# A change to a kernel

A Trainium2 kernel in raw Bass. Each change is traced through the code before it is run; then its result is given, and at the end why.

## The inputs

From the reference program:

~~~python
kernel_name = 'mk_conv_seq_d2_conv_nhwc768_r4_295d19'
~~~

The reference program's inputs, by name, type and shape:

~~~text
x: float32 [1, 48, 48, 192]
L0_conv_qkv_w: float32 [192, 576]
L0_conv_qkv_b: float32 [576]
L0_conv_proj_w: float32 [192, 192]
L0_conv_proj_b: float32 [192]
L0_conv_rel_pos_h: float32 [95, 16]
L0_conv_rel_pos_w: float32 [95, 16]
L0_conv_ln1_g: float32 [192]
L0_conv_ln1_b: float32 [192]
L0_conv_ln2_g: float32 [192]
L0_conv_ln2_b: float32 [192]
L0_conv_mlp_w1: float32 [192, 768]
L0_conv_mlp_b1: float32 [768]
L0_conv_mlp_w2: float32 [768, 192]
L0_conv_mlp_b2: float32 [192]
L1_conv_g1: float32 [192]
L1_conv_be1: float32 [192]
L1_conv_g2: float32 [192]
L1_conv_be2: float32 [192]
L1_conv_w1: float32 [8, 24, 24, 2]
L1_conv_b1: float32 [8, 24, 2]
L1_conv_w2: float32 [8, 24, 24, 2]
L1_conv_b2: float32 [8, 24, 2]
L1_conv_fc1_w: float32 [192, 768]
L1_conv_fc1_b: float32 [768]
L1_conv_fc2_w: float32 [768, 192]
L1_conv_fc2_b: float32 [192]
~~~

## The kernel

This version passes the check below. Parts that the changes do not touch are left out, as marked.

~~~python
from contextlib import ExitStack
import concourse.bass as bass
from concourse import mybir
F32 = mybir.dt.float32
F16 = mybir.dt.float16
ALU = mybir.AluOpType
ACT = mybir.ActivationFunctionType
AX = mybir.AxisListType.X
ds = bass.ds
S = 48
N = S * S
C = 192
C2 = C // 2
NH = 12
HD = C // NH
SCALE = HD ** -0.5
T = 96
NT = N // T
CT = 4
NC = NT // CT
CW = CT * T
HID = 4 * C
HM = HID // 128
KT = N // 128
QW = 2 * CW
NQ = N // QW
STEPS = NQ * KT
GS = STEPS // NQ
MP = 5
MW = 464
# ... lines 31 to 37 stand in the diff
R3 = S // 3
NV = 9
QR = 3 * HD + 4 * R3
# ... lines 41 to 55 left out
def wait_used(eng, sem, count):
    if not (isinstance(count, int) and count <= 0):
        eng.wait_ge(sem, count)
def norm_chunk(dve, nc, src, stats, mv, rstd, dst, sem, n, dst_free, beside_root=lambda: None):
    dve.nop(nofuse=True)
    for t in range(CT):
        ins = nc.vector.bn_stats(stats[:, t, :], src[:, t, :])
# ... lines 63 to 66 left out
        ins = nc.vector.bn_aggr(mv[:, t, :], stats[:, t, :])
    ins.then_inc(sem["mean"], 1)
    dve.wait_ge(sem["mean"], n + 1)
    nc.vector.tensor_scalar(rstd[:, 0, :], mv[:, :, 1], EPS, None, ALU.add).then_inc(sem["var"], 1)
    beside_root()
    dve.wait_ge(sem["rstd"], n + 1)
    dst_free()
    for t in range(CT):
        ins = nc.vector.tensor_scalar(dst[:, t, :], src[:, t, :], mv[:, t, 0:1], rstd[:, 1, t:t + 1],
                                      ALU.subtract, ALU.mult)
    ins.then_inc(sem["out"], 1)
def norm_root(pool, nc, rstd, sem, n):
    pool.wait_ge(sem["var"], n + 1)
    nc.gpsimd.tensor_tensor(rstd[:, 1, :], rstd[:, 0, :], rstd[:, 2, :], ALU.pow).then_inc(sem["rstd"], 1)
def build(nc, d, out):
    ctx = ExitStack()
    with ctx:
        def sb(name, shape, dt=F32, where=ctx):
            return where.enter_context(nc.sbuf_tensor(name, shape, dt))
        def sem(name):
            return ctx.enter_context(nc.semaphore(name))
# ... lines 88 to 94 stand in the diff
        attn = sb("attn", [T, NT, C])
        v_all = sb("v_all", [128, NH, KT, HD])
        w_qkv = sb("w_qkv", [C2 + 1, 2, 3 * C])
        w_proj = sb("w_proj", [C2, 2, C])
        w_up = [sb("w_up0", [C2, 2, 2, HID], F16)]
        w_dn = [sb("w_dn0", [128, 2, HM, C], F16)]
        b_up = [sb(f"b_up{i}", [128, HM]) for i in range(2)]
        gain = [sb(f"gain{i}", [C2, 2]) for i in range(3)]
# ... lines 103 to 109 stand in the diff
        dft_h = sb("dft_h", [2 * S, 2, 2 * S])
        f_w = sb("f_w", [C2, 2, 2, 2, C2])
# ... lines 112 to 114 left out
        xin = sb("xin", [T, CT, C])
        xh2 = [sb(f"xh{i}", [T, CT, C]) for i in range(2)]
# ... lines 117 to 137 stand in the diff
            r3 = sb("r3", [T, NT, C], F32, r)
        qc, kc = (sb(n, [128, 2, N], F16) for n in ("qc", "kc"))
# ... lines 140 to 147 stand in the diff
            o_sb = sb("o_sb", [128, 2, CW], F32, r)
            w_up_f = [sb(f"w_up_f{i}", [C2, 2, HID], F32, r) for i in range(2)]
            w_dn_f = [sb(f"w_dn_f{i}", [128, HM, C], F32, r) for i in range(2)]
        with ExitStack() as r:
            hid_f = sb("hid_f", [128, HM, CW], F32, r)
# ... lines 153 to 170 left out
        ps = ctx.enter_context(nc.psum_tensor("ps", [128, 8, 512], F32))
        first_in = sem("first_in")
# ... lines 173 to 179 left out
        x_hi = sem("x_hi")
        x_lo = sem("x_lo")
# ... lines 182 to 189 stand in the diff
        ln1 = norm_sems("ln1")
        t1_ps = sem("t1_ps")
        xnt_ok = sem("xnt_ok")
        kq_ps = sem("kq_ps")
        kq_hi = sem("kq_hi")
        kq_lo = sem("kq_lo")
# ... lines 196 to 205 stand in the diff
        k_in = [sem("k_in0"), sem("k_in1")]
        qv_in = [sem("qv_in0"), sem("qv_in1")]
        wk_ok = sem("wk_ok")
        rel_pair = sem("rel_pair")
# ... lines 210 to 231 left out
        up0 = {k: sem(f"mlp0_{k}") for k in ("up_ps", "act", "hi", "lo", "dn_ps", "sum")}
        up1 = {k: sem(f"mlp1_{k}") for k in ("up_ps", "act", "hi", "lo", "dn_ps", "sum")}
# ... lines 234 to 260 left out
        y_out = sem("y_out")
        block = ctx.enter_context(nc.Block())
# ... lines 263 to 269 stand in the diff
        def load_consts(eng):
            load(eng, w_proj[:, :, :], d["L0_conv_proj_w"].rearrange("(k p) n -> p k n", p=C2))
            for i, bu in enumerate(("L0_conv_mlp_b1", "L1_conv_fc1_b")):
# ... lines 273 to 277 left out
            for i, nm in enumerate(("L0_conv_proj_b", "L0_conv_mlp_b2", "L1_conv_g1", "L1_conv_be1", "L1_conv_fc2_b")):
                load(eng, rows[:, i, :], d[nm].rearrange("(o c) -> o c", o=1).to_broadcast([T, C]))
# ... lines 280 to 284 left out
            for r in range(2):
                load(eng, f_b2[r * S:(r + 1) * S, :], d["f_b2"][r:r + 1, :].to_broadcast([S, C]))
# ... lines 287 to 292 left out
        def wait_consts(eng):
            eng.wait_ge(consts, ALL_CONSTS)
# ... lines 295 to 300 stand in the diff
                k = x // 6 * 5 + x % 6 + LEAD
                if x % 6 < 5:
                    if not (last and k // GU >= NQ - 1):
                        at[x].append(("max", k // GU + 1, k % GU))
                elif k % GU == GROUP_K and not (last and k // GU >= NQ):
                    at[x].append(("mt", k // GU, 0))
            for q in range(NQ):
                if not (first and q == 0):
                    at[2 * q * GS + 11].append(("out", q - 1, 0))
# ... lines 310 to 318 left out
        before = [("max", 0, k) for k in range(GU)] + [("max", 1, k) for k in range(LEAD)]
# ... lines 320 to 328 left out
        def ring_slot(n, p, u):
            if is_at(n, NH - 1) and flat(n)[u][:2] == ("out", 1):
# ... lines 331 to 333 left out
            return (p * STEPS + s) % 4
        RING = 3
# ... lines 336 to 352 stand in the diff
            first(w_qkv[0:C2, :, :], d["L0_conv_qkv_w"].rearrange("(k p) n -> p k n", p=C2))
            first(w_qkv[C2:C2 + 1, 1, :], d["L0_conv_qkv_b"])
# ... lines 355 to 361 stand in the diff
                if c + 3 < NC:
                    load_x(c + 3)
                sp.wait_ge(kq_lo, c * 4 + 4)
# ... lines 365 to 382 stand in the diff
                for r, part in enumerate((0, 0, 1)):
                    sp.dma_start(ka[r * HD:(r + 1) * HD, p, :],
# ... lines 385 to 402 stand in the diff
                b = (p + q) % 2
                sp.wait_ge(unit_ok, count)
                sp.dma_start(m_d[b].rearrange("(k t) -> k t", t=128), mneg[:, :]).then_inc(m_out, 16)
                sp.wait_ge(m_out, 16 * (n * NQ + q + 1))
                sp.dma_start(qv[QR:QR + 1, b, :, :],
                             m_d[b:b + 1, :].unsqueeze(1).to_broadcast([1, NV, QW])).then_inc(qv_in[b], 16)
            def period(n, p):
                last = is_at(n, NH - 1)
# ... lines 411 to 418 left out
                if not is_at(n, NH - 2):
# ... lines 420 to 422 left out
                m_through_dram(n + 1, 1 - p, 0, units_to(n, "mt", NQ))
# ... lines 424 to 438 stand in the diff
            load_qv(0, 0, 0)
            m_through_dram(0, 0, 0, before.index(("mt", 0, 0)) + 1)
            load_c(1, 1)
            for i, (up, dn) in enumerate((("L0_conv_mlp_w1", "L0_conv_mlp_w2"), ("L1_conv_fc1_w", "L1_conv_fc2_w"))):
# ... lines 443 to 447 left out
            rounds(sp, NH // 2 - 1, two_periods)
            period(NH - 2, 0)
            period(NH - 1, 1)
            def load_xr(c):
                wait_used(sp, xb_ok, c)
                sp.dma_start(xin[:, :, :], x_t[:, ds(c * CT, CT), :]).then_inc(xr_in, 16)
            u1_t = u1_d.rearrange("(t a) r k c -> (a r k) t c", a=2)
            u2_t = u2_d.rearrange("(t a) r k c -> (a r k) t c", a=2)
            def store_u1(c):
                sp.wait_ge(u_ok, c + 1)
                sp.dma_start(u1_t[:, ds(c * CT, CT), :], u_sb[:, :, :]).then_inc(u_out, 16)
# ... lines 459 to 466 left out
            sp.wait_ge(u_out, 16 * NC)
            def f_load(g):
                for r in range(2):
                    sp.dma_start(f_in[r * S:(r + 1) * S, g % 2, :, :],
                                 u1_d[:, r, ds(g * KG, KG), :]).then_inc(f_in_ok[g % 2], 16)
# ... lines 472 to 484 left out
            def load_u2(c):
                wait_used(sp, iw_ps, c)
                sp.dma_start(u_sb[:, :, :], u2_t[:, ds(c * CT, CT), :]).then_inc(u2_in, 16)
            def store_out(c):
                sp.wait_ge(up1["sum"], c + 1)
                sp.dma_start(out_t[:, ds(c * CT, CT), :], y_sb[:, :, :]).then_inc(y_out, 16)
# ... lines 491 to 497 left out
            store_out(NC - 1)
            sp.wait_ge(y_out, 16 * NC)
        @block.gpsimd
        def _(pool):
            nc.gpsimd.memset(rstd[:, 2, :], -0.5).then_inc(exponent, 1)
# ... lines 503 to 505 left out
                ins = nc.gpsimd.memset(xnt[i][C2:C2 + 1, :, :], 1.0)
# ... lines 507 to 516 stand in the diff
            def copy_v(n, p):
                nc.gpsimd.tensor_copy(v_ext[:, p, :, 0:HD],
                                      v_all[:, ds(n, 1), :, :].rearrange("p o j c -> p (o j) c")).then_inc(v_in, 1)
# ... lines 520 to 522 left out
            for w in w_up_f + w_dn_f:
                nc.gpsimd.tensor_scalar(w[:, :, :], w[:, :, :], WS, None, ALU.mult).then_inc(w_scaled, 1)
            pool.wait_ge(w_scaled, 4)
            for i in range(2):
                for f, hi in ((w_up_f[i], w_up[i][:, :, 0, :]), (w_dn_f[i], w_dn[i][:, 0, :, :])):
                    nc.gpsimd.tensor_copy(hi, f[:, :, :]).then_inc(w_hi, 1)
            pool.wait_ge(w_hi, 4)
            for i in range(2):
                for f, hi, lo in ((w_up_f[i], w_up[i][:, :, 0, :], w_up[i][:, :, 1, :]),
                                  (w_dn_f[i], w_dn[i][:, 0, :, :], w_dn[i][:, 1, :, :])):
                    nc.gpsimd.tensor_tensor(lo, f[:, :, :], hi, ALU.subtract).then_inc(w_pair, 1)
# ... lines 534 to 538 left out
            def lo_of_hidden(c, sems, tiles=range(HM)):
                for m in tiles:
                    pool.wait_ge(sems["hi"], c * HM + m + 1)
                    nc.gpsimd.tensor_tensor(hid[:, m, 1, :], hid_f[:, m, :], hid[:, m, 0, :],
                                            ALU.subtract).then_inc(sems["lo"], 1)
            def residual(c):
                pool.wait_ge(xr_in, 16 * (c + 1))
                wait_used(pool, x1_ok, c)
                nc.gpsimd.tensor_tensor(xb[:, :, :], xin[:, :, :],
                                        rows[:, 0:1, :].to_broadcast([T, CT, C]), ALU.add).then_inc(xb_ok, 1)
            def bias_into(c, row, norm, done):
                pool.wait_ge(norm["out"], c + 1)
                x1_c = x1[:, ds(c * CT, CT), :]
                nc.gpsimd.tensor_tensor(x1_c, x1_c, rows[:, row:row + 1, :].to_broadcast([T, CT, C]),
                                        ALU.add).then_inc(done, 1)
# ... lines 554 to 564 left out
            def skip(c):
                pool.wait_ge(h1_ok, c + 1)
                nc.gpsimd.tensor_tensor(r3[:, ds(c * CT, CT), :], h1[:, :, :], y_sb[:, :, :],
                                        ALU.add).then_inc(r3_ok, 1)
# ... lines 569 to 572 left out
            skip(NC - 1)
            def block1(c, more):
                lo_of_hidden(c, up1, range(POOL_TILES))
                if more:
                    norm_root(pool, nc, rstd, ln4, c + 1)
                    bias_into(c + 1, 4, ln4, x3b_ok)
            norm_root(pool, nc, rstd, ln4, 0)
            bias_into(0, 4, ln4, x3b_ok)
# ... lines 581 to 590 stand in the diff
            def in_key_order(x):
                return x.rearrange("p (j a b) -> p a j b", j=3, b=R3)
            def gain_bias(c):
                act.wait_ge(t1_ps, c + 1)
                wait_used(act, v_ps, c - 1)
                for k in range(2):
                    nc.scalar.activation(xnt[c % 2][0:C2, k, :], ps[0:C2, k, 0:CW], ACT.Identity,
                                         bias=shift[0][:, k:k + 1], scale=gain[0][:, k:k + 1])
                    nc.scalar.activation(in_key_order(xnk[c % 2][0:C2, k, :]),
                                         ps[0:C2, k, 0:CW].rearrange("p (a j b) -> p a j b", j=3, b=R3),
# ... lines 601 to 645 stand in the diff
            def attn_transposed(c, bank=4):
                act.wait_ge(at_ps, c + 1)
                wait_used(act, pr_ps, c)
                nc.scalar.activation(at_t[:, :, :], ps[0:C2, bank:bank + 2, 0:CW], ACT.Copy).then_inc(att_ok, 1)
            def norm_transposed(c, i, ps_sem, done, bank=4):
                act.wait_ge(ps_sem, c + 1)
                wait_used(act, x_lo, c + i * NC)
                for k in range(2):
                    nc.scalar.activation(xnt_f[:, k, :], ps[0:C2, bank + k, 0:CW], ACT.Identity,
                                         bias=shift[1 + i][:, k:k + 1], scale=gain[1 + i][:, k:k + 1])\
                      .then_inc(done, 1)
                act.wait_ge(done, 2 * c + 2)
                nc.scalar.activation(chunk_of(xnt_all, c)[:, :, 0, :], xnt_f[:, :, :], ACT.Copy).then_inc(x_hi, 1)
# ... lines 659 to 678 left out
            def out_group(n, p, q):
                par = (NQ * p + q) % 2
# ... lines 681 to 687 left out
                nc.scalar.activation(o_sb[:, par, :], ps[:, 7, 0:CW], ACT.Copy).then_inc(o_ok, 1)
            wait_consts(act)
            nc.scalar.activation(f_wn[:, :, :], f_w[:, 0, :, 1, :], ACT.Copy, scale=-1.0).then_inc(fw_neg, 1)
# ... lines 691 to 698 left out
            def gelus(c, i, sems, between):
                wait_used(act, sems["lo"], c * HM)
                def hi(m):
                    act.wait_ge(sems["act"], c * HM + m + 1)
                    nc.scalar.activation(hid[:, m, 0, :], hid_f[:, m, :], ACT.Copy).then_inc(sems["hi"], 1)
                for m in range(HM):
# ... lines 705 to 707 left out
                    nc.scalar.activation(hid_f[:, m, :], ps[:, m % 2, 0:CW], ACT.Gelu,
                                         bias=b_up[i][:, m:m + 1], scale=1 / WS).then_inc(sems["act"], 1)
# ... lines 710 to 714 left out
            def spectrum(c):
                act.wait_ge(fw_ps, c + 1)
                wait_used(act, u_out, 16 * c)
                nc.scalar.activation(u_sb[:, :, :].rearrange("p (a b) c -> p a (b c)", a=2),
                                     ps[0:4 * KF, 6:8, 0:2 * C], ACT.Copy).then_inc(u_ok, 1)
# ... lines 720 to 731 left out
            def f_transformed(g):
                act.wait_ge(fh_ps, g + 1)
                wait_used(act, f1_ps, g)
                nc.scalar.activation(f_x[:, :, :, :, :].rearrange("p a k r h -> p a (k r h)"),
                                     ps[0:C2, 0:2, 0:KG * 2 * S], ACT.Copy).then_inc(fx_ok, 1)
            def f_inverse(g):
# ... lines 738 to 741 left out
                nc.scalar.activation(f_u[:, 4, :], ps[0:2 * S, 6, 0:C], ACT.Copy).then_inc(fu_ok, 1)
# ... lines 743 to 765 left out
        def _(pe):
            def mm(o, l, r, start=True, stop=True):
                return nc.tensor.matmul(o, l, r, start=start, stop=stop)
# ... lines 769 to 774 left out
            pe.wait_ge(first_in, FIRST)
            def transpose_chunk(c):
                pe.wait_ge(ln1["out"], c + 1)
# ... lines 778 to 782 left out
            for c in range(NC):
# ... lines 784 to 786 left out
                for i in range(4):
                    wait_used(pe, kq_lo, 4 * (c - 1) + i + 1)
                    col = (C if i < 2 else 0) + (i % 2) * C2
                    xn = (xnk if i < 2 else xnt)[c % 2]
                    mm(ps[0:C2, 2 + i, 0:CW], w_qkv[0:C2, 0, col:col + C2], xn[0:C2, 0, :], stop=False)
                    mm(ps[0:C2, 2 + i, 0:CW], w_qkv[:, 1, col:col + C2], xn[:, 1, :],
# ... lines 793 to 795 left out
                for j in range(3):
                    o = ps[:, 6 + j // 2, (j % 2) * C:(j % 2 + 1) * C]
# ... lines 798 to 837 stand in the diff
                other = group // NQ % 2 if group > 0 else 0
                hp, q = (p + other) % 2, group % NQ
                if kind == "max" and q == 0 and k == 0:
                    pe.wait_ge(c_in[hp], 128 * (heads_like(n, p) + 1 + (p if other else 0)))
                if not (isinstance(count, int) and count < RING):
                    ends = is_at(n, NH - 1) and kind == "out" and group > 0
                    pe.wait_ge(unit_ok, count - (0 if ends else RING - 1))
                if kind == "max":
                    qt, w = q * GT + k // MP, k % MP * MW
                    end = min(w + MW, N)
# ... lines 848 to 860 left out
            def attn_transposed(c, bank=4):
                pe.wait_ge(at_ok, c + 1)
                wait_used(pe, xn2_ok, 2 * c)
                transposes(at_c, bank).then_inc(at_ps, 1)
# ... lines 865 to 871 left out
            def norm_transposed(c, norm, done, bank=4):
                pe.wait_ge(norm["out"], c + 1)
                transposes(xh2[0], bank).then_inc(done, 1)
            def heads_like(n, p):
                return half[0] if half[0] is not None else n // 2
            half = [None]
            for u, unit in enumerate(before):
# ... lines 879 to 882 left out
            def scores(n, p, s, j):
                k0, q = (s % GS) * 128, s // GS
                if j == 0 and (s >= 2 or not is_at(n, 0)):
# ... lines 886 to 892 stand in the diff
                    ins.then_inc(s_ps, 1)
            def values(n, p, s):
# ... lines 895 to 898 left out
                for e in range(2):
                    for j in range(2):
                        r = 32 * (2 * e + j)
                        ins = nc.tensor.matmul(ps[r:r + 32, 7, 0:CW], v_ext[:, p, (s + e) % GS, :],
# ... lines 903 to 906 left out
            def period(n, p):
                at, u = units_of(n), 0
                pe.wait_ge(k_in[p], 48 * (heads_like(n, p) + 1))
# ... lines 910 to 948 left out
            def up(c, i, sems, before_tile):
# ... lines 950 to 961 left out
                pe.wait_ge(x_hi, i * NC + c + 1)
                hi_products(0)
                hi_products(1)
                pe.wait_ge(x_lo, i * NC + c + 1)
# ... lines 966 to 972 left out
            def down(c, i, sems, half_way):
# ... lines 974 to 985 left out
                pe.wait_ge(sems["hi"], (c + 1) * HM - 1)
# ... lines 987 to 989 left out
                pe.wait_ge(sems["hi"], (c + 1) * HM)
                for t in (0, 2):
                    hi_products(t, range(HM - 1, HM))
                pe.wait_ge(sems["lo"], (c + 1) * HM)
# ... lines 994 to 1024 left out
            pe.wait_ge(u_ok, NC - 1)
# ... lines 1026 to 1062 left out
            pe.wait_ge(up0["sum"], NC)
            pe.wait_ge(u_ok, NC)
# ... lines 1065 to 1088 left out
        def _(dve):
            def norm1(c):
                dve.wait_ge(x_in[c % 2], 16 * (c // 2 + 1))
                norm_chunk(dve, nc, xin2[c % 2], stats, mv, rstd, xh2[c % 2], ln1, c,
# ... lines 1093 to 1107 stand in the diff
                    nc.vector.tensor_tensor(lo, x, hi, ALU.subtract).then_inc(kq_lo, 1)
                dve.wait_ge(v_ps, c + 1)
                for j in range(3):
# ... lines 1111 to 1137 stand in the diff
                nc.vector.tensor_tensor(x[:, :, 1, :], xnt_f[:, :, :], x[:, :, 0, :], ALU.subtract).then_inc(x_lo, 1)
            def projected(c, bank=6):
                dve.wait_ge(pr_ps, c + 1)
                dve.wait_ge(xb_ok, c + 1)
                x1_c = x1[:, ds(c * CT, CT), :]
                nc.vector.tensor_tensor(x1_c.rearrange("p (a b) c -> p a (b c)", a=2), ps[0:T, bank:bank + 2, 0:2 * C],
                                        xb[:, :, :].rearrange("p (a b) c -> p a (b c)", a=2),
                                        ALU.add).then_inc(x1_ok, 1)
# ... lines 1146 to 1148 left out
            def ring_unit(n, p, unit, count, slot):
# ... lines 1150 to 1161 left out
                elif kind == "mt":
                    if not (is_at(n, 0) and group == 0):
                        dve.wait_ge(m_out, 16 * (n * NQ + group))
                    nc.vector.tensor_scalar(mneg[:, :], ps[0:GT, slot, 0:128], -1.0, None,
                                            ALU.mult).then_inc(unit_ok, 1)
                else:
# ... lines 1168 to 1174 left out
                    nc.vector.tensor_tensor(a.rearrange("p (h t) c -> p h t c", h=2), o[:, :, :, 0:HD],
                                            r.unsqueeze(3).to_broadcast([T, 2, CT, HD]),
                                            ALU.mult).then_inc(unit_ok, 1)
# ... lines 1178 to 1194 left out
            def mlp_sum(c, sems, res_ok, free):
# ... lines 1196 to 1198 left out
                nc.vector.scalar_tensor_tensor(out=y_sb[:, :, :].rearrange("p (a b) c -> p a (b c)", a=2),
                                               in0=ps[0:T, 2:4, 0:2 * C], scalar=1 / WS,
                                               in1=x1[:, ds(c * CT, CT), :].rearrange("p (a b) c -> p a (b c)", a=2),
                                               op0=ALU.mult, op1=ALU.add).then_inc(sems["sum"], 1)
            def block0(c, more):
# ... lines 1204 to 1212 left out
                nc.vector.tensor_tensor(h1[:, :, :], xh2[1][:, :, :],
                                        rows[:, 2:3, :].to_broadcast([T, CT, C]), ALU.mult).then_inc(h1_mul, 1)
                dve.wait_ge(h1_mul, c + 1)
                nc.vector.tensor_tensor(h1[:, :, :], h1[:, :, :],
                                        rows[:, 3:4, :].to_broadcast([T, CT, C]), ALU.add).then_inc(h1_ok, 1)
            chunks(dve, block0)
            for g in range(G):
# ... lines 1220 to 1227 left out
                nc.vector.tensor_tensor(f_y[:, 4, :], ps[0:2 * S, 6, 0:C], f_b2[:, :], ALU.add).then_inc(fy_ok, 1)
# ... lines 1229 to 1232 left out
                nc.vector.tensor_tensor(f_o[:, :, :], f_y[:, :, :], f_c[:, :, :], ALU.subtract).then_inc(fo_ok, 1)
            dve.wait_ge(r3_ok, NC)
            def lo_of_hidden(c, tiles):
                for m in tiles:
                    dve.wait_ge(up1["hi"], c * HM + m + 1)
                    nc.vector.tensor_tensor(hid[:, m, 1, :], hid_f[:, m, :], hid[:, m, 0, :],
                                            ALU.subtract).then_inc(up1["lo"], 1)
            def inverse(c, beside_root):
                dve.wait_ge(iw_ps, c + 1)
                x3_c = x1[:, ds(c * CT, CT), :]
                nc.vector.tensor_tensor(x3_c.rearrange("p (a b) c -> p a (b c)", a=2), ps[0:T, 6:8, 0:2 * C],
                                        r3[:, ds(c * CT, CT), :].rearrange("p (a b) c -> p a (b c)", a=2),
                                        ALU.add).then_inc(x3_ok, 1)
# ... lines 1246 to 1263 left out
def constants():
# ... lines 1265 to 1267 left out
    mask = np.zeros((128, 3), np.float32)
# ... lines 1269 to 1278 left out
    row, col = rh % R3 == x, rw % R3 == x
    c["c_onehot"] = np.concatenate([row, row, col, col, np.ones((1, N))]).astype(np.float16)
    c["c_onehot_c"] = np.concatenate([rh == r[:, None], rw == r[:, None]]).astype(np.float16)
    esel = np.zeros((S, 2 * HD), np.float16)
# ... lines 1283 to 1307 left out
def kernel(**inputs):
# ... lines 1309 to 1316 left out
    for short, name in (("c_rel_h", "L0_conv_rel_pos_h"), ("c_rel_w", "L0_conv_rel_pos_w")):
        table = np.ascontiguousarray(inputs[name])
# ... lines 1319 to 1331 left out
~~~

## The check

Each version is built for the chip and then run in the instruction-level simulator with its race detector on. The run must end, and the outputs must be finite and agree with the reference within bounds. A version can fail by a data race, a semaphore race, a deadlock, NaN or inf, wrong values, a read of memory that it has not written, or a refusal by the build. The simulator fills memory that was never written with NaN and refuses most reads of bytes that still belong to an earlier tile. The race detector takes semaphore waits and drains, with what follows from them, as order. Queue order serves between TensorE's matmuls and transposes, except in the row-tile case below; on another engine it does not order a compute instruction's write after an earlier compute instruction's read, whatever the distance. It also counts as data races, when nothing orders them, two engines on one PSUM bank and 32-partition quadrant, reads included; two matmuls from different row tiles of one tiling mode into one bank and quadrant; and two Pool instructions in which different Q7 cores both read or both write the same 16 partitions, the cores being counted from each operand's start partition. A wait on an engine's compute instruction covers its earlier compute instructions. Most reads of SBUF or PSUM bytes last written under another tensor's name are refused, padding included.

## Change 1, to the kernel above

~~~diff
--- before.py
+++ after.py
@@ -31,7 +31,9 @@
 GT = KT // NQ
 GU = GT * MP
 LEAD = 15
-NG = 6
+H3 = 3
+OR = 6
+OT = S // OR
 KF = S // 2 + 1
 NB = 8
 BS = C // NB
@@ -88,7 +90,8 @@
         def norm_sems(name):
             return {k: sem(f"{name}_{k}") for k in ("stats", "mean", "var", "rstd", "out")}
         kq_d = nc.dram_tensor("kq_d", (2, 2, C, N), F16).ap()
-        q_d = nc.dram_tensor("q_d", (2, NH, 128, N), F16).ap()
+        qw_d = nc.dram_tensor("qw_d", (2, C, N), F16).ap()
+        rel_d = nc.dram_tensor("rel_d", (2, NH, 2 * S, N), F16).ap()
         m_d = nc.dram_tensor("m_d", (2, QW), F16).ap()
         u1_d = nc.dram_tensor("u1_d", (S, 2, KF, C), F32).ap()
         u2_d = nc.dram_tensor("u2_d", (S, 2, KF, C), F32).ap()
@@ -103,7 +106,7 @@
         shift = [sb(f"shift{i}", [C2, 2]) for i in range(3)]
         rows = sb("rows", [T, 5, C])
         ident = sb("ident", [128, 128])
-        mask = sb("mask", [128, 3])
+        mask = sb("mask", [2 * S, 3])
         sel = sb("sel", [128, 2, HD + 1])
         dft_w = sb("dft_w", [T, 4 * KF])
         idft_w = sb("idft_w", [4 * KF, T])
@@ -117,21 +120,21 @@
         stats = sb("stats", [T, CT, 6])
         mv = sb("mv", [T, CT, 2])
         rstd = sb("rstd", [T, 3, CT])
-        tmp16 = sb("tmp16", [128, 4, 2 * NG * S], F16)
+        khlw = sb("khlw", [C2, 2, 2, 2, CW], F16)
         mx_p = sb("mx_p", [128, KT, MP])
         mx = sb("mx", [128, KT])
         mneg = sb("mneg", [GT, 128], F16)
         rden = sb("rden", [T, 2 * CT])
-        esel = sb("esel", [S, 2 * HD], F16)
+        half_of = sb("half_of", [2 * S, 2])
         with ExitStack() as r:
             khl = sb("khl", [C2, 2, 4, 2, CW], F16, r)
-            rel = [sb(f"rel{i}", [S, S, S], F32, r) for i in range(2)]
-            rel_hi = [sb(f"rel_hi{i}", [S, S, S], F16, r) for i in range(2)]
+            rel = [sb(f"rel{i}", [2 * S, S, S], F32, r) for i in range(2)]
+            rel_hi = [sb(f"rel_hi{i}", [2 * S, S, S], F16, r) for i in range(2)]
             xnt = [sb(f"xnt{i}", [C2 + 1, 2, CW], F32, r) for i in range(2)]
             xnk = [sb(f"xnk{i}", [C2 + 1, 2, CW], F32, r) for i in range(2)]
             xin2 = [xin, sb("xin1", [T, CT, C], F32, r)]
         with ExitStack() as r:
-            stage = [sb(f"stage{i}", [128, NG, N], F16, r) for i in range(2)]
+            stage = [[sb(f"stage_{part}{i}", [2 * S, H3, N], F16, r) for part in ("hi", "lo")] for i in range(2)]
         with ExitStack() as r:
             x1 = sb("x1", [T, NT, C], F32, r)
             xnt_all = sb("xnt_all", [C2, NC, 2, 2, CW], F16, r)
@@ -140,8 +143,8 @@
         qv = sb("qv", [128, 2, NV, QW], F16)
         ka = sb("ka", [128, 2, N], F16)
         with ExitStack() as r:
-            q48 = sb("q48", [128, NH, N], F16, r)
-            stat = [sb(f"stat{i}", [128, S, 128], F16, r) for i in range(2)]
+            q96 = [sb(f"q96_{k}", [2 * S, 2, H3, N], F16, r) for k in ("h", "w")]
+            stat = [sb(f"stat{i}", [2 * S, S, 2 * S], F16, r) for i in range(2)]
         with ExitStack() as r:
             v_ext = sb("v_ext", [128, 2, KT, 32], F32, r)
             prob = sb("prob", [128, 4, QW], F32, r)
@@ -182,8 +185,7 @@
         exponent = sem("exponent")
         ones_row = sem("ones_row")
         rel_in = sem("rel_in")
-        zeroed = sem("zeroed")
-        stat_sel = sem("stat_sel")
+        halves = sem("halves")
         rel_h16 = sem("rel_h16")
         stat_done = sem("stat_done")
         x_in = [sem("x_in0"), sem("x_in1")]
@@ -196,10 +198,13 @@
         v_ps = sem("v_ps")
         v_ok = sem("v_ok")
         kq_out = [sem("kq_out0"), sem("kq_out1")]
-        q48_in = [sem("q48_in"), sem("q48_in_last")]
+        qw_ok = sem("qw_ok")
+        kqw_out = [sem("kqw_out0"), sem("kqw_out1")]
+        qh_in = [sem(f"qh_in{i}") for i in range(NC // 2)]
+        qw_in = sem("qw_in")
         op_ps = sem("op_ps")
         op_hi = sem("op_hi")
-        op_out = sem("op_out")
+        op_lo = sem("op_lo")
         q_out = [sem("q_out0"), sem("q_out1")]
         onehot_in = [sem("onehot_in_k"), sem("onehot_in_c")]
         c_in = [sem("c_in0"), sem("c_in1")]
@@ -263,7 +268,7 @@
         x_t = d["x"].rearrange("(t p) c -> p t c", p=T)
         out_t = out.rearrange("(t p) c -> p t c", p=T)
         NCONST = [0]
-        FIRST = 16 * 6
+        FIRST = 16 * 5
         def load(eng, dst, src):
             eng.dma_start(dst, src, allow_slow_non_contiguous=True).then_inc(consts, 16)
             NCONST[0] += 16
@@ -295,6 +300,7 @@
         ALL_CONSTS = 16 * (1 + 4 + 2 + 5 + 4 + 1 + 2 + 2 * NB)
         assert GU * 6 == 2 * GS * 5
         GROUP_K = LEAD % 5 + 5
+        STORES = 16 * 12
         def units(first, last):
             at = {x: [] for x in range(2 * STEPS)}
             for x in range(2 * STEPS):
@@ -336,17 +342,35 @@
         assert U_HEAD % RING == 0 and MW * (MP - 1) < N <= MW * MP <= 512 * MP
         POOL_TILES = 4
         AT_SLOT, PROJECT_SLOT, NORM_SLOT = 64, 72, 92
+        def operand_tiles(s, i):
+            b = 2 * (i % 4)
+            if s % 2 == 0:
+                o = [x[:, :, i * OR * S:(i + 1) * OR * S].rearrange("p n (b y) -> p b n y", b=2) for x in stage[s % 2]]
+                return o, ps[0:2 * S, b:b + 2, 0:9 * S].rearrange("p b (n y) -> p b n y", n=H3)
+            o = [x[:, :, :].rearrange("p n (h w) -> p (n h) w", w=S)[:, :, i * OR:(i + 1) * OR]
+                 .rearrange("p x (b y) -> p x b y", b=2) for x in stage[s % 2]]
+            return o, ps[0:2 * S, b:b + 2, 0:9 * S].rearrange("p b (x y) -> p x b y", y=3)
         @block.sync
         def _(sp):
             def load_x(c):
                 wait_used(sp, ln1["out"], c - 1)
                 sp.dma_start(xin2[c % 2][:, :, :], x_t[:, c * CT:(c + 1) * CT, :]).then_inc(x_in[c % 2], 16)
-            def load_q48(c):
-                sp.wait_ge(kq_out[c % 2], 64 * (c // 2 + 1))
-                for r, part in enumerate((0, 1, 0)):
-                    sp.dma_start(q48[r * HD:(r + 1) * HD, :, c * CW:(c + 1) * CW],
-                                 kq_d[1, part, :, c * CW:(c + 1) * CW].rearrange("(n c) t -> c n t", c=HD))\
-                      .then_inc(q48_in[c == NC - 1], 16)
+            def load_q96(k, c2):
+                cols = slice(2 * c2 * CW, 2 * (c2 + 1) * CW)
+                for e in range(2):
+                    for r, part in enumerate((0, 1, 0)):
+                        src = (kq_d[1, part], qw_d[part])[k][:, cols].rearrange("(x e c) t -> e c x t", e=2, c=HD)
+                        row = e * S + r * HD
+                        dst = q96[k][row:row + HD, :, :, cols].rearrange("p g i t -> p (g i) t")
+                        sp.dma_start(dst, src[e]).then_inc(qw_in if k else qh_in[c2], 16)
+            def load_q_rows(c2):
+                for c in (2 * c2, 2 * c2 + 1):
+                    sp.wait_ge(kq_out[c % 2], 64 * (c // 2 + 1))
+                load_q96(0, c2)
+            def load_q_columns(c2):
+                for c in (2 * c2, 2 * c2 + 1):
+                    sp.wait_ge(kqw_out[c % 2], 32 * (c // 2 + 1))
+                load_q96(1, c2)
             def first(dst, src):
                 sp.dma_start(dst, src, allow_slow_non_contiguous=True).then_inc(first_in, 16)
             load_x(0)
@@ -355,7 +379,6 @@
             first(gain[0][:, :], d["L0_conv_ln1_g"].rearrange("(k p) -> p k", p=C2))
             first(shift[0][:, :], d["L0_conv_ln1_b"].rearrange("(k p) -> p k", p=C2))
             first(ident[:, :], d["c_ident"])
-            first(mask[:, :], d["c_mask"])
             load_x(1)
             load_x(2)
             for c in range(NC):
@@ -365,18 +388,25 @@
                 for i in range(4):
                     dst = kq_d[i // 2, :, (i % 2) * C2:(i % 2 + 1) * C2, c * CW:(c + 1) * CW]
                     sp.dma_start(dst.rearrange("l p t -> p l t"), khl[:, c % 2, i, :, :]).then_inc(kq_out[c % 2], 16)
-                if c > 0:
-                    load_q48(c - 1)
-            load_q48(NC - 1)
+                if c in (2, 4):
+                    load_q_rows(c // 2 - 1)
+                sp.wait_ge(qw_ok, c * 2 + 2)
+                for i in range(2):
+                    dst = qw_d[:, i * C2:(i + 1) * C2, c * CW:(c + 1) * CW]
+                    sp.dma_start(dst.rearrange("l p t -> p l t"), khlw[:, c % 2, i, :, :]).then_inc(kqw_out[c % 2], 16)
+                if c in (2, 4):
+                    load_q_columns(c // 2 - 1)
+            load_q_rows(NC // 2 - 1)
+            load_q_columns(NC // 2 - 1)
             load_consts(sp)
             def load_c(n, p):
-                parts = [(qc[0:HD, p, :], q_d[0, ds(n, 1), 0:HD, :]),
+                parts = [(qc[0:HD, p, :], kq_d[1, 0:1, ds(n * HD, HD), :]),
                          (kc[0:HD, p, :], kq_d[0, 0:1, ds(n * HD, HD), :])]
                 for i in range(3):
                     r = HD + i * R3
-                    parts.append((qc[r:r + R3, p, :], q_d[0, ds(n, 1), 2 * HD + 2 * i * R3:2 * HD + (2 * i + 1) * R3, :]))
+                    parts.append((qc[r:r + R3, p, :], rel_d[0, ds(n, 1), 2 * i * R3:(2 * i + 1) * R3, :]))
                     r += S
-                    parts.append((qc[r:r + R3, p, :], q_d[1, ds(n, 1), HD + 2 * i * R3:HD + (2 * i + 1) * R3, :]))
+                    parts.append((qc[r:r + R3, p, :], rel_d[1, ds(n, 1), 2 * i * R3:(2 * i + 1) * R3, :]))
                 for dst, src in parts:
                     sp.dma_start(dst, src.rearrange("o p t -> (o p) t")).then_inc(c_in[p], 16)
             def load_k(n, p):
@@ -385,18 +415,19 @@
                                  kq_d[0, part:part + 1, ds(n * HD, HD), :].rearrange("o p t -> (o p) t"))\
                       .then_inc(k_in[p], 16)
             def load_qv(n, q, b):
-                def rows(ab, r0, r1):
-                    return q_d[ab, ds(n, 1), r0:r1, q * QW:(q + 1) * QW].rearrange("o p t -> p o t")
+                def rows(ab, i):
+                    return rel_d[ab, ds(n, 1), 2 * i * R3:2 * (i + 1) * R3, q * QW:(q + 1) * QW]\
+                        .rearrange("o p t -> p o t").to_broadcast([2 * R3, 3, QW])
                 v3 = qv[:, b, :, :].rearrange("p (i j) t -> p i j t", j=3)
-                parts = [(qv[0:2 * HD, b, :, :], rows(0, 0, 2 * HD).to_broadcast([2 * HD, NV, QW])),
-                         (qv[2 * HD:3 * HD, b, :, :], rows(1, 0, HD).to_broadcast([HD, NV, QW]))]
+                parts = [(qv[r * HD:(r + 1) * HD, b, :, :],
+                          kq_d[1, part:part + 1, ds(n * HD, HD), q * QW:(q + 1) * QW]
+                          .rearrange("o p t -> p o t").to_broadcast([HD, NV, QW]))
+                         for r, part in enumerate((0, 1, 0))]
                 for i in range(3):
                     r = 3 * HD
-                    parts.append((v3[r:r + 2 * R3, i, :, :],
-                                  rows(0, 2 * HD + 2 * i * R3, 2 * HD + 2 * (i + 1) * R3).to_broadcast([2 * R3, 3, QW])))
+                    parts.append((v3[r:r + 2 * R3, i, :, :], rows(0, i)))
                     r += 2 * R3
-                    parts.append((v3[r:r + 2 * R3, :, i, :],
-                                  rows(1, HD + 2 * i * R3, HD + 2 * (i + 1) * R3).to_broadcast([2 * R3, 3, QW])))
+                    parts.append((v3[r:r + 2 * R3, :, i, :], rows(1, i)))
                 for dst, src in parts:
                     sp.dma_start(dst, src).then_inc(qv_in[b], 16)
             def m_through_dram(n, p, q, count):
@@ -424,15 +455,20 @@
             for s in range(4):
                 g, ab = s // 2, s % 2
                 if s == 3:
-                    sp.wait_ge(q_out[0], 32)
+                    sp.wait_ge(q_out[0], 2 * STORES)
                     for p in range(2):
                         sp.dma_start(kc[HD:HD + 2 * S, p, :], d["c_onehot_c"]).then_inc(onehot_in[1], 16)
-                    sp.wait_ge(q_out[1], 16)
+                    sp.wait_ge(q_out[1], STORES)
                     load_c(0, 0)
-                sp.wait_ge(op_out, (s + 1) * S // 2)
-                sp.dma_start(q_d[ab, g * NG:(g + 1) * NG].rearrange("n p t -> p n t"),
-                             stage[s % 2][:, :, :]).then_inc(q_out[s % 2], 16)
-            sp.wait_ge(q_out[1], 32)
+                sp.wait_ge(op_lo, (s + 1) * OT)
+                for e in range(2):
+                    for hl in range(2):
+                        for i in range(3):
+                            heads, row = rel_d[ab, 2 * H3 * g:2 * H3 * (g + 1)], (2 * i + hl) * R3
+                            sp.dma_start(heads[:, row:row + R3, :].rearrange("(i e) p t -> e p i t", e=2)[e],
+                                         stage[s % 2][hl][e * S + i * R3:e * S + (i + 1) * R3, :, :])\
+                              .then_inc(q_out[s % 2], 16)
+            sp.wait_ge(q_out[1], 2 * STORES)
             for p in range(2):
                 sp.dma_start(ka[3 * HD:QR + 1, p, :], d["c_onehot"]).then_inc(onehot_in[0], 16)
             load_k(0, 0)
@@ -507,10 +543,25 @@
             ins.then_inc(ones_row, 1)
             pool.wait_ge(ones_row, 1)
             nc.gpsimd.memset(f_w[:, :, :, :, :], 0.0).then_inc(fw_zero, 1)
-            nc.gpsimd.memset(stat[1][0:S, :, HD + 2 * S:], 0.0).then_inc(zeroed, 1)
+            def columns_first(c):
+                wait_used(pool, kqw_out[c % 2], 32 * (c // 2))
+                for i in range(2):
+                    pool.wait_ge(kq_lo, 4 * c + 3 + i)
+                    nc.gpsimd.tensor_copy(khlw[:, c % 2, i, :, :].rearrange("p l (w h) -> p l w h", w=S),
+                                          khl[:, c % 2, 2 + i, :, :].rearrange("p l (h w) -> p l w h", w=S))\
+                      .then_inc(qw_ok, 1)
+            norm_root(pool, nc, rstd, ln1, 0)
+            norm_root(pool, nc, rstd, ln1, 1)
+            nc.gpsimd.memset(half_of[:, :], 0.0).then_inc(halves, 1)
+            pool.wait_ge(halves, 1)
+            nc.gpsimd.memset(half_of[0:S, 0:1], 1.0).then_inc(halves, 1)
+            pool.wait_ge(halves, 2)
+            nc.gpsimd.tensor_scalar(half_of[:, 1:2], half_of[:, 0:1], -1.0, 1.0, ALU.mult, ALU.add).then_inc(halves, 1)
             for c in range(NC):
-                norm_root(pool, nc, rstd, ln1, c)
-            pool.wait_ge(op_ps, 2 * S)
+                if c + 2 < NC:
+                    norm_root(pool, nc, rstd, ln1, c + 2)
+                columns_first(c)
+            pool.wait_ge(op_ps, 4 * OT)
             nc.gpsimd.memset(v_ext[:, :, :, HD:HD + 1], 1.0)
             nc.gpsimd.memset(v_ext[:, :, :, HD + 1:32], 0.0).then_inc(v_one, 1)
             pool.wait_ge(v_ok, 3 * NC)
@@ -581,10 +632,11 @@
             chunks(pool, block1)
         @block.scalar
         def _(act):
-            act.dma_start(rel[0][:, :, :], d["c_rel_h"]).then_inc(rel_in, 16)
-            act.dma_start(rel[1][:, :, :], d["c_rel_w"]).then_inc(rel_in, 16)
-            act.dma_start(esel[:, :], d["c_esel"]).then_inc(rel_in, 16)
             act.wait_ge(first_in, FIRST)
+            for e in range(2):
+                act.dma_start(rel[0][e * S:(e + 1) * S, :, :], d["c_rel_h"]).then_inc(rel_in, 16)
+                act.dma_start(rel[1][e * S:(e + 1) * S, :, :], d["c_rel_w"]).then_inc(rel_in, 16)
+                act.dma_start(mask[e * S:(e + 1) * S, :], d["c_mask"][0:S, :]).then_inc(rel_in, 16)
             nc.scalar.activation(w_qkv[0:C2, :, C:2 * C], w_qkv[0:C2, :, C:2 * C], ACT.Copy, scale=SCALE)
             nc.scalar.activation(w_qkv[C2:C2 + 1, 1, C:2 * C], w_qkv[C2:C2 + 1, 1, C:2 * C], ACT.Copy,
                                  scale=SCALE).then_inc(wk_ok, 1)
@@ -601,45 +653,36 @@
                                          ACT.Identity, bias=shift[0][:, k:k + 1],
                                          scale=gain[0][:, k:k + 1]).then_inc(xnt_ok, 1)
             gain_bias(0)
-            act.wait_ge(rel_in, 48)
-            for i in range(2):
+            def table_hi(i):
+                act.wait_ge(rel_in, 96)
                 nc.scalar.activation(rel_hi[i][:, :, :], rel[i][:, :, :], ACT.Copy).then_inc(rel_h16, 1)
-            def selectors():
-                nc.scalar.activation(stat[0][0:S, :, 0:2 * HD],
-                                     esel[:, :].unsqueeze(1).to_broadcast([S, S, 2 * HD]), ACT.Copy)
-                nc.scalar.activation(stat[1][0:S, :, 0:HD],
-                                     esel[:, 0:HD].unsqueeze(1).to_broadcast([S, S, HD]), ACT.Copy)\
-                  .then_inc(stat_sel, 1)
-            def table(i, l):
-                c0 = (2 * HD, HD)[i]
-                act.wait_ge(rel_pair, 2)
-                o = stat[i][0:S, :, c0:c0 + 2 * S].rearrange("p x (i l r) -> p x i l r", l=2, r=R3)
-                nc.scalar.activation(o[:, :, :, l, :], rel_hi[i][:, :, :].rearrange("p x (i r) -> p x i r", r=R3),
-                                     ACT.Copy).then_inc(stat_done, 1)
+            def table(i, e):
+                act.wait_ge(rel_pair, i + 1)
+                act.wait_ge(halves, 3)
+                nc.scalar.activation(stat[i][:, :, e * S:(e + 1) * S], rel_hi[i][:, :, :], ACT.Copy,
+                                     scale=half_of[:, e:e + 1]).then_inc(stat_done, 1)
             for c in range(NC):
                 if c + 1 < NC:
                     gain_bias(c + 1)
-                if c == 1:
-                    selectors()
-                elif c > 1:
+                if c < 2:
+                    table_hi(c)
+                else:
                     table((c - 2) // 2, c % 2)
                 wait_used(act, kq_out[c % 2], 64 * (c // 2))
                 for i in range(4):
                     act.wait_ge(kq_ps, 4 * c + i + 1)
                     nc.scalar.activation(khl[:, c % 2, i, 0, :], ps[0:C2, 2 + i, 0:CW], ACT.Copy).then_inc(kq_hi, 1)
-            def op_hi_of(i, ab, par, first):
-                act.wait_ge(op_ps, i + 1)
-                if not first:
-                    act.wait_ge(op_out, i - 3)
-                nc.scalar.activation(tmp16[:, par, :].rearrange("p (a b) -> p a b", a=2),
-                                     ps[:, 2 * par:2 * par + 2, 0:NG * S], ACT.Copy,
-                                     scale=mask[:, ab:ab + 1]).then_inc(op_hi, 1)
-            for par in range(4):
-                op_hi_of(par, 0, par, True)
+            for p in range(2):
+                act.wait_ge(kq_out[p], 64 * NC // 2)
+            act.wait_ge(qw_ok, 2 * NC)
+            act.wait_ge(stat_done, 4)
             for s in range(4):
-                with act.Fori(s * S // 8 + (s == 0), (s + 1) * S // 8) as i:
-                    for par in range(4):
-                        op_hi_of(4 * i + par, s % 2, par, False)
+                if s >= 2:
+                    act.wait_ge(q_out[s % 2], STORES)
+                for i in range(OT):
+                    act.wait_ge(op_ps, s * OT + i + 1)
+                    out_hi, x = operand_tiles(s, i)
+                    nc.scalar.activation(out_hi[0], x, ACT.Copy).then_inc(op_hi, 1)
             def attn_chunk(c):
                 wait_used(act, at_ps, c)
                 nc.scalar.activation(at_c[:, :, :], attn[:, ds(c * CT, CT), :], ACT.Copy).then_inc(at_ok, 1)
@@ -798,40 +841,31 @@
                     mm(o, xk[0:C2, 0, j * 128:(j + 1) * 128], w_qkv[0:C2, 0, 2 * C:3 * C], stop=False)
                     ins = mm(o, xk[:, 1, j * 128:(j + 1) * 128], w_qkv[:, 1, 2 * C:3 * C], start=False)
                 ins.then_inc(v_ps, 1)
-            pe.wait_ge(q48_in[0], 48 * (NC - 1))
             pe.wait_ge(stat_done, 4)
-            pe.wait_ge(stat_sel, 1)
-            pe.wait_ge(zeroed, 1)
             pe.wait_ge(v_ok, 3 * NC)
             pe.wait_ge(kq_lo, 4 * NC)
-            def op_tile(s, i, tile, par, first):
-                g, ab = s // 2, s % 2
-                if not first:
-                    pe.wait_ge(op_out, tile - 3)
-                for j in range(2):
-                    r = 2 * i + j
-                    if ab == 0:
-                        q = q48[0:S, g * NG:(g + 1) * NG, ds(r * S, S)]
+            def op_tile(s, i):
+                g, tile = s // 2, s * OT + i
+                if tile >= 4:
+                    pe.wait_ge(op_lo, tile - 3)
+                for j in range(OR):
+                    r, bank = OR * i + j, ps[0:2 * S, 2 * (i % 4) + j // 3, 0:9 * S]
+                    if s % 2 == 0:
+                        x = q96[0][:, g, :, r * S:(r + 1) * S]
+                        o = bank.rearrange("p (n y) -> p n y", n=H3)[:, :, (j % 3) * S:(j % 3 + 1) * S]
                     else:
-                        q = q48[0:S, g * NG:(g + 1) * NG, :].rearrange("p n (h w) -> p n w h", w=S)[:, :, ds(r, 1), :]
-                        q = q.rearrange("p n o h -> p n (o h)")
-                    ins = mm(ps[:, 2 * par + j, 0:NG * S].rearrange("p (n w) -> p n w", n=NG),
-                             stat[ab][0:S, ds(r, 1), :].rearrange("p o m -> p (o m)"), q)
+                        x = q96[1][:, g, :, :].rearrange("p i (b w h) -> p (i b) w h", b=NC, w=S)[:, :, r, :]
+                        o = bank.rearrange("p (x z y) -> p x z y", y=3, z=8)[:, :, :, j % 3]
+                    ins = mm(o, stat[s % 2][:, r, :], x)
                 ins.then_inc(op_ps, 1)
             for s in range(4):
-                base = s * S // 2
-                if s == 0:
-                    for par in range(4):
-                        op_tile(0, par, par, par, True)
-                with pe.Fori(1 if s == 0 else 0, NC - (s == 0)) as i:
-                    for par in range(4):
-                        op_tile(s, 4 * i + par, 4 * i + par + base, par, False)
-                if s == 0:
-                    pe.wait_ge(q48_in[1], 48)
-                    for par in range(4):
-                        tile = 4 * (NC - 1) + par
-                        op_tile(s, tile, tile, par, False)
-            pe.wait_ge(op_out, 2 * S)
+                for i in range(OT):
+                    if s == 0:
+                        pe.wait_ge(qh_in[(OR * (i + 1) - 1) // 16], 96)
+                    elif s == 1 and i == 0:
+                        pe.wait_ge(qw_in, 96 * NC // 2)
+                    op_tile(s, i)
+            pe.wait_ge(op_lo, 4 * OT)
             pe.wait_ge(onehot_in[1], 32)
             def ring_unit(n, p, unit, count, slot):
                 kind, group, k = unit
@@ -886,7 +920,7 @@
                     pe.wait_ge(p_ok, n * STEPS + s - 1)
                 v = (2 - s % GS // 6) * 3 + 2 - s % 3
                 if s % GS == 0 and j == 0:
-                    pe.wait_ge(qv_in[(p + q) % 2], 144 * (3 * heads_like(n, p) + (3 * p + q) // 2 + 1))
+                    pe.wait_ge(qv_in[(p + q) % 2], 160 * (3 * heads_like(n, p) + (3 * p + q) // 2 + 1))
                 ins = mm(ps[:, 3 + 2 * (s % 2) + j, 0:CW], ka[0:QR + 1, p, k0:k0 + 128],
                          qv[0:QR + 1, (p + q) % 2, v, j * CW:(j + 1) * CW])
                 if j == 1:
@@ -1093,15 +1127,16 @@
                            lambda: wait_used(dve, t1_ps, c - 1))
             norm1(0)
             norm1(1)
-            dve.wait_ge(rel_h16, 2)
-            dve.wait_ge(first_in, FIRST)
-            for i in range(2):
+            def table_parts(i):
+                dve.wait_ge(rel_h16, i + 1)
                 nc.vector.scalar_tensor_tensor(out=rel_hi[i][:, :, :], in0=rel_hi[i][:, :, :],
-                                               scalar=mask[0:S, 2:3], in1=rel[i][:, :, :],
+                                               scalar=mask[:, 2:3], in1=rel[i][:, :, :],
                                                op0=ALU.mult, op1=ALU.add).then_inc(rel_pair, 1)
             for c in range(NC):
                 if c + 2 < NC:
                     norm1(c + 2)
+                if c < 2:
+                    table_parts(c)
                 for i in range(4):
                     dve.wait_ge(kq_hi, 4 * c + i + 1)
                     lo, hi, x = khl[:, c % 2, i, 1, :], khl[:, c % 2, i, 0, :], ps[0:C2, 2 + i, 0:CW]
@@ -1111,27 +1146,16 @@
                     nc.vector.tensor_copy(v_all[:, :, ds(c * 3 + j, 1), :].rearrange("p n o c -> p n (o c)"),
                                           ps[:, 6 + j // 2, (j % 2) * C:(j % 2 + 1) * C]
                                           .rearrange("p (n c) -> p n c", c=HD)).then_inc(v_ok, 1)
-            def operand(s, i, tile, par):
-                g, ab = s // 2, s % 2
-                dve.wait_ge(op_hi, tile + 1)
-                st = stage[s % 2]
-                if ab == 0:
-                    o = st[:, :, ds(i * 2 * S, 2 * S)].rearrange("p n (r w) -> p r n w", r=2)
-                else:
-                    o = st[:, :, :].rearrange("p n (h w) -> p w n h", w=S)[:, ds(i * 2, 2), :, :]
-                nc.vector.tensor_tensor(o, ps[:, 2 * par:2 * par + 2, 0:NG * S].rearrange("p r (n w) -> p r n w", n=NG),
-                                        tmp16[:, par, :].rearrange("p (r n w) -> p r n w", r=2, n=NG),
-                                        ALU.subtract).then_inc(op_out, 1)
             for p in range(2):
                 dve.wait_ge(kq_out[p], 64 * NC // 2)
             dve.wait_ge(stat_done, 4)
             for s in range(4):
                 if s >= 2:
-                    dve.wait_ge(q_out[s % 2], 16)
-                base = s * S // 2
-                with dve.Fori(0, S // 8) as i:
-                    for par in range(4):
-                        operand(s, 4 * i + par, 4 * i + par + base, par)
+                    dve.wait_ge(q_out[s % 2], STORES)
+                for i in range(OT):
+                    dve.wait_ge(op_hi, s * OT + i + 1)
+                    (out_hi, out_lo), x = operand_tiles(s, i)
+                    nc.vector.tensor_tensor(out_lo, x, out_hi, ALU.subtract).then_inc(op_lo, 1)
             def lo_of_input(c, i):
                 dve.wait_ge(x_hi, i * NC + c + 1)
                 x = chunk_of(xnt_all, c)
~~~

### Trace

1. The hunks in order:
- Constants: `NG` is replaced by `H3=3`, `OR=6`, `OT=8`.
- DRAM: `q_d` becomes `qw_d` and `rel_d`.
- SBUF: `mask` has 96 rows, `khlw` and `half_of` are new, `tmp16` and `esel` go. `rel` and `rel_hi` have 96 partitions. `stage` is split hi/lo, `q96` replaces `q48`, `stat` is [96,48,96].
- Semaphores: `halves`, `qw_ok`, `kqw_out`, `qh_in`, `qw_in`, `op_lo` are new. `FIRST` is 80 and `STORES` 192.
- `operand_tiles` maps banks 2(i%4) and 2(i%4)+1.
- SP: `load_q96`, the `qw_d` stores, new `load_c`/`load_qv` sources, 12 stores per s.
- Pool: `columns_first`, `half_of`, reordered `norm_root`.
- ACT: loads of rel and mask, `table_hi`, `table`, the hi parts.
- PE: `op_tile` unrolled, and the count 160.
- DVE: `table_parts` and the lo parts.

2. Counts.
- `first` runs for two w_qkv pieces, gain, shift and ident: 5·16=80=`FIRST`.
- `rel_in` receives 2·3·16=96, which is the wait.
- `load_q96` makes 2·3 DMAs, so 96 per c2. `qh_in[c2]` is waited at 96 and `qw_in` at 96·3=288.
- `load_qv` has 3+6 parts plus the m row, 10·16=160. `load_c` has 2+6=8, so 128.
- The stores are 2·2·3=12 DMAs, 192=`STORES`.
All agree.

3. Is `mask` written before DVE reads `mask[:, 2:3]`, now that its own `first_in` wait is gone? `table_parts(i)` waits `rel_h16` i+1. ACT increments that after `act.wait_ge(rel_in, 96)`, which covers both mask halves. `half_of` is built under `halves` 1, 2, 3, and `table` waits 3. The `tensor_scalar` reading `half_of[:, 0:1]` follows the wait at 2. Both are ordered.

4. Shapes of the operand pass.
- For s even, a bank holds 3 heads × 144 columns = 432 ≤ 512. Matmul j writes y = (j%3)·48 and onward in bank j//3, and `operand_tiles` reads "(n y)" with y=144, landing in stage columns i·288 + b·144 + y.
- For s odd, rhs is `(i b) w h` with i·b=18 and h=8, so [96,18,8]. The output is (x z y) with z=8, y=3, also [96,18,8]. Row index (i·6+b)·8+h is head·48+row, which agrees with `khlw` written as (w h) inside each 8-row chunk.
- Head 6g+2i+e in `rel_d` matches "(x e c)" with x=3g+i.
Values line up. Each matmul starts its own group and nothing accumulates, so clearing the bank's bits harms nothing.

5. Ring of the banks. `op_tile` waits `op_lo` tile−3. Tile 4 waits 1, and DVE's tile 0 came after `op_hi` 1, so ACT has left banks 0 and 1 too. The last tile, 31, waits 28. DVE on tile t waits `op_hi` t+1, so ACT and DVE do not touch one bank and quadrant together: ACT moves on to another pair. The PE instruction writing a pair again is behind both readers.

6. Does the reordered Pool stream deadlock? Pool runs root 0, root 1, then at c=0 root 2 and `columns_first(0)` (waits `kq_lo` 3 and 4). DVE at c=0 needs root 2 only, then produces `kq_lo` 1..4. At c=1 it needs root 3, which follows `columns_first(0)`. `columns_first(2)` waits `kqw_out[0]` 32, from SP's stores at c=0, which need `qw_ok` 2. No cycle arises.

7. `khlw` reuse is guarded by `wait_used(pool, kqw_out[c % 2], 32 * (c // 2))`: at c=4, 64 means chunks 0 and 2 are both stored.

8. `khl` now has a new reader: Pool copies `khl[:, c % 2, 2 + i, :, :]`. Is the next writer of that slot behind it? ACT writes `khl[:, c % 2, i, 0, :]` after `wait_used(act, kq_out[c % 2], 64 * (c // 2))` and `kq_ps`. Neither names `qw_ok`. An indirect chain is possible:
- ACT at c=2 writes slot 0, and Pool's reader is `columns_first(0)`. ACT first ran `gain_bias(3)`, which waits `t1_ps` 4. PE transposes chunk 3 after `ln1["out"]` 4, and DVE's norm 3 waits `rstd` 4. Pool's root 3 stands at its c=1, after `columns_first(0)`. Ordered.
- ACT at c=3: `gain_bias(4)`, root 4 at Pool c=2, after `columns_first(1)`. Ordered.
- ACT at c=4: `gain_bias(5)`, root 5 at Pool c=3, after `columns_first(2)`. Ordered.
- ACT at c=5: `if c + 1 < NC` is false, so there is no `gain_bias(6)`. The reader is `columns_first(3)`, issued after root 5, the last root.

9. Other routes to ACT's chunk 5, slot 1, i=2:
- `kq_out[1]` ≥ 128 means the kq stores of chunks 1 and 3 are done. SP issues chunk 3's kq stores before `sp.wait_ge(qw_ok, 8)`; the latest `qw_ok` wait ahead of them is 6, covering `columns_first(2)` only.
- `table(1, 1)` waits `rel_pair` 2 and `halves` 3, both early.
- `kq_ps` 23 comes from PE after `kq_lo` 19, from DVE's chunk 4. DVE's chunk 4 waits `kq_hi` and `v_ps`, and runs no norm at c=4 because c+2=6.
- ACT's chunk 4 writes wait `kq_out[0]` 128, chunks 0 and 2.
- PE lines 784 to 786 and 793 to 795 are left out, but they are unchanged code and `qw_ok` is new. After root 5, Pool's only increments in this phase are of `qw_ok`, waited on here by SP alone. SP after `qw_ok` 8 feeds `kqw_out[1]` and then `kq_out[0]` for chunk 4; no printed wait before ACT's chunk 5 uses either at that value.
So Pool's read of chunk 3 in slot 1 (both i) is unordered with ACT's hi write of chunk 5, and with DVE's lo write, which waits only on `kq_hi`. The Trainium skill's architecture overview says each engine has its own stream and synchronises only by semaphores, so issue time gives no order.

10. Does the later `act.wait_ge(qw_ok, 2 * NC)` close it? It stands after the whole c loop and protects `stage` aliasing, not chunk 5's write. `columns_first(5)` and (4) have no later `khl` writer, so those pass.

11. Remaining places: `stage` in reused space is behind `kq_out`, `qw_ok` 12 and `stat_done` 4 on ACT, and DVE follows through `op_hi`. Reuse of `stage` at s≥2 waits `STORES` on both engines. `v_ext` memset waits `op_ps` 32, all reads of `q96` and `stat`. Nothing earlier fails, and the full space total cannot be formed from the printed lines.

12. Forecast: deadlock, counts and shapes hold. The missing order at the last reuse of `khl` slot 1 exists on every schedule, whether or not the bytes are really overwritten in time. The race detector should report Pool's `columns_first(3)` read against ACT's chunk 5 write.

Verdict before the run: it fails with a data race (chance of passing: 8 in 100).

### Result

The version failed with a data race.

~~~text
RaceCondition: Single-core race (core 0)
WRITE(khl) without proper synchronization with prior op READ(khl) which is Pool instruction #27, but this WRITE is only synchronized with Pool instructions through #26.
Prior Instruction I-1052 :  PL TensorCopy wait:S[kq_lo]>=15 out=[dt.float16@khlw_set+1536:[[3072, 96], [1, 768]]] in=[dt.float16@khl_set+4608:[[6144, 96], [384, 2], [1, 48], [48, 8]]]  update:S[qw_ok]++1
Current Instruction I-1443 : ACT Activation wait:S[kq_ps]>=23 out=[dt.float16@khl_set+4608:[[6144, 96], [1, 384]]] in=[dt.float32@ps_set+2048:[[4096, 96], [1, 384]], 0, 1, 0] func=ActivationFunctionType.Copy  update:S[kq_hi]++1
~~~

## Trying a fix

Steps 8 and 9 found this. Pool #27, with `kq_lo` 15 = 4·3+3, is `columns_first(3)` at i=0; ACT's `kq_ps` 23 = 4·5+2+1 is chunk 5 at i=2. Both use `khl` offset 4608 = 3072+1536. ACT needs `qw_ok` at 2·(c−1).

~~~diff
--- before.py
+++ after.py
@@ -670,4 +670,5 @@
                     table((c - 2) // 2, c % 2)
                 wait_used(act, kq_out[c % 2], 64 * (c // 2))
+                wait_used(act, qw_ok, 2 * (c - 1))
                 for i in range(4):
                     act.wait_ge(kq_ps, 4 * c + i + 1)
~~~

At c=5 ACT waits for 8, so both copies of `columns_first(3)` precede its hi writes, and DVE's lo writes follow through `kq_hi`. The awaited copies need only chunk c−2's `kq_lo`, root c and older stores, so no cycle appears. Later `qw_ok` increments follow the counted ones on Pool. No space changes. The main risk is a fault in the operand pass that this race hid. Chance of passing: 83 in 100.

The patched version passed the check.

The run confirms that the one added wait removes the race and that no further fault shows in the operand pass in the simulator; it was not run on a chip. The patch cures the fault. Its wait decides only at c=5, since the trips before it were already ordered. It gives up the freedom of ACT's chunk 5 hi writes at `i` 0 and 1, whose bytes Pool does not read, to overlap Pool's copy of chunk 3.

## Why change 1 failed

The rule that decides the case comes from the code and the message: a slot's writer must be ordered after every reader. The Trainium skill's architecture overview says that engines synchronise only through semaphores, so a late Pool on a chip could copy chunk 5's values into `qw_d`'s chunk 3 (not run). Before the change Pool did not read `khl`, and ACT's wait on `kq_out` counted the SP stores.

The trace in hindsight. The trace's forecast was right, and by the real cause. Steps 8 and 9 decided it, and they hold: `gain_bias(6)` is missing, root 5 is the last root, and the latest `qw_ok` wait ahead of chunk 3's stores asks for 6. Recounted, `kq_lo` 19 for `kq_ps` 23, `kq_out[0]` 128, and the counts 160, 288 and 432 agree with the code.

The chain in step 8 through `t1_ps`, and what step 9 says of PE, rested partly on left-out PE lines; the message settles the route for chunk 5. The patched version, which differs by one wait, bears out steps 2 to 7 and 11 for the simulator. The message does not name the DVE lo write of step 9; it is ordered in the patched version through `kq_hi`.

To carry over. When a change adds a reader to a double-buffered tile, check that each write that reuses a slot is ordered after that reader too, by its own wait or by a chain of waits, and trace the last trips by hand, where a prefetch that gave accidental order stops.
